# A change to a kernel

A Trainium2 kernel in raw Bass. Each change is traced through the code before it is run; then its result is given, and at the end why.

## The inputs

The reference program's inputs, by name, type and shape:

~~~text
x: float32 [32, 128, 128]
ctx_1024: float32 [32, 77, 128]
fside_Bx16xSxS2_0: float32 [32, 16, 128, 77]
mask_BxS2_bf1: bool [32, 77]
L0_attn_Wq: float32 [128, 128]
L0_attn_bq: float32 [128]
L0_attn_Wk: float32 [128, 128]
L0_attn_bk: float32 [128]
L0_attn_Wv: float32 [128, 128]
L0_attn_bv: float32 [128]
L0_xattn_Wq: float32 [128, 128]
L0_xattn_bq: float32 [128]
L0_xattn_Wkv: float32 [128, 256]
L0_xattn_bkv: float32 [256]
L0_xattn_Wp: float32 [128, 128]
L0_xattn_bp: float32 [128]
L0_ffn_gate_w: float32 [8, 128]
L0_ffn_wg: float32 [8, 64, 128]
L0_ffn_wu: float32 [8, 64, 128]
L0_ffn_wd: float32 [8, 128, 64]
L0_ffn_sg: float32 [64, 128]
L0_ffn_su: float32 [64, 128]
L0_ffn_sd: float32 [128, 64]
L1_attn_norm_w: float32 [128]
L1_attn_norm_b: float32 [128]
L1_attn_qkv_w: float32 [3072, 128]
L1_attn_out_w: float32 [128, 1024]
L1_xattn_ln_gamma: float32 [128]
L1_xattn_ln_beta: float32 [128]
L1_xattn_w_q: float32 [128, 1024]
L1_xattn_w_kv: float32 [128, 2048]
L1_xattn_w_out: float32 [1024, 128]
L1_xattn_b_out: float32 [128]
L1_xattn_gate: float32 [1]
L1_ffn_ln1_w: float32 [128]
L1_ffn_ln1_b: float32 [128]
L1_ffn_w1: float32 [512, 128]
L1_ffn_b1: float32 [512]
L1_ffn_ln2_w: float32 [512]
L1_ffn_ln2_b: float32 [512]
L1_ffn_w2: float32 [128, 512]
L1_ffn_b2: float32 [128]
L2_attn_Wq: float32 [128, 128]
L2_attn_bq: float32 [128]
L2_attn_Wk: float32 [128, 128]
L2_attn_bk: float32 [128]
L2_attn_Wv: float32 [128, 128]
L2_attn_bv: float32 [128]
L2_attn_Wo: float32 [128, 128]
L2_attn_bo: float32 [128]
L2_xattn_wq_w: float32 [128, 128]
L2_xattn_wk_w: float32 [128, 128]
L2_xattn_wv_w: float32 [128, 128]
L2_xattn_proj_w: float32 [128, 128]
L2_xattn_proj_b: float32 [128]
L2_ffn_w_router: float32 [128, 8]
L2_ffn_w1: float32 [8, 128, 512]
L2_ffn_w2: float32 [8, 256, 128]
L3_attn_Wq: float32 [128, 1024]
L3_attn_Wk: float32 [128, 1024]
L3_attn_Wv: float32 [128, 1024]
L3_attn_Wo: float32 [1024, 128]
L3_attn_bo: float32 [128]
L3_xattn_Wq1: float32 [8, 128, 16]
L3_xattn_Wk1: float32 [8, 128, 16]
L3_xattn_Wv1: float32 [8, 128, 16]
L3_xattn_Wo1: float32 [128, 128]
L3_xattn_Wq2: float32 [8, 128, 16]
L3_xattn_Wk2: float32 [8, 128, 16]
L3_xattn_Wv2: float32 [8, 128, 16]
L3_xattn_Wo2: float32 [128, 128]
L3_xattn_E1: float32 [64, 128]
L3_xattn_D1: float32 [128, 64]
L3_xattn_E2: float32 [64, 128]
L3_xattn_D2: float32 [128, 64]
L3_xattn_g1: float32 [128]
L3_xattn_b1: float32 [128]
L3_xattn_g2: float32 [128]
L3_xattn_b2: float32 [128]
L3_xattn_g3: float32 [128]
L3_xattn_b3: float32 [128]
L3_ffn_w_gate: float32 [512, 128]
L3_ffn_w_up: float32 [512, 128]
L3_ffn_w_down: float32 [128, 512]
~~~

## The kernel

This version passes the check below. Parts that the changes do not touch are left out, as marked.

~~~python
from contextlib import ExitStack, contextmanager
import concourse.bass as bass
from concourse import mybir
P = 128
D = 128
B = 32
T = 128
S2 = 77
G = 4
LANES = 2
LOOPS = B // (G * LANES)
EPS = 1e-5
# ... lines 13 to 41 left out
        self.core, self.nc, self.name = core, core.nc, name
# ... lines 43 to 49 left out
    def sem(self, name):
        self.sems.append(self.nc.alloc_semaphore(f"{self.name}_{name}"))
        return self.sems[-1]
# ... lines 53 to 58 left out
class Residual:
    def __init__(self, st, g=G, turned=True):
        self.st, self.nc, self.core, self.g = st, st.nc, st.core, g
# ... lines 62 to 64 left out
        self.bn = st.sb("bn", [P, LANES, g, 6])
        self.mv = st.sb("mv", [P, LANES, g, 2])
        self.ve = st.sb("ve", [P, LANES, g])
        self.rstd = st.sb("rstd", [P, LANES, g])
# ... lines 69 to 73 left out
        self.bn_ready = st.sem("bn_ready")
        self.var_ready = st.sem("var_ready")
        self.eps_added = st.sem("eps_added")
        self.rstd_ready = st.sem("rstd_ready")
    def pool_copy(self, pool, i, p, n):
        pool.wait_ge(self.x_written, n)
        at = i * (self.g * LANES) + p * self.g
        pool.tensor_copy(self.xg[:, p], self.core.x[:, bass.ds(at, self.g), :]).then_inc(self.x_copied, 1)
# ... lines 82 to 91 left out
    def dve_stats(self, dve, p, n, y, ready, count):
        dve.wait_ge(ready, count)
        dve.wait_ge(self.x_copied, n)
        dve.tensor_tensor(self.r[:, p], y, self.xg[:, p], ALU.add).then_inc(self.sum_ready, 1)
        self.dve_moments(dve, p, n)
    def dve_moments(self, dve, p, n):
        dve.wait_ge(self.sum_ready, n)
        for b in range(self.g):
            last = dve.bn_stats(self.bn[:, p, b, :], self.r[:, p, b, :])
        last.then_inc(self.bn_ready, 1)
        self.core.wait_load(dve, "const")
        dve.wait_ge(self.bn_ready, n)
        for b in range(self.g):
            last = dve.bn_aggr(self.mv[:, p, b, :], self.bn[:, p, b, :])
        last.then_inc(self.var_ready, 1)
    def pool_rstd(self, pool, p, n):
        pool.wait_ge(self.var_ready, n)
        pool.tensor_tensor(self.ve[:, p, :], self.mv[:, p, :, 1], self.core.eps[:, 0:self.g], ALU.add).then_inc(self.eps_added, 1)
        pool.wait_ge(self.eps_added, n)
        pool.tensor_tensor(self.rstd[:, p, :], self.ve[:, p, :], self.core.mhalf[:, 0:self.g],
                           ALU.pow).then_inc(self.rstd_ready, 1)
    def dve_write(self, dve, i, p, n):
        dve.wait_ge(self.rstd_ready, n)
        at = i * (self.g * LANES) + p * self.g
# ... lines 116 to 120 left out
def quantized_attention(core):
    nc = core.nc
    with Stage(core, "l0a") as st:
# ... lines 124 to 143 left out
        with nc.Block() as block:
# ... lines 145 to 210 left out
            def _(dve):
                res.dve_credit(dve)
                with dve.Fori(0, LOOPS) as i:
# ... lines 214 to 227 left out
                    for p in range(LANES):
                        dve.wait_ge(top_ready, i * LANES + p + 1)
                        dve.tensor_tensor(s32[:, p], s16[:, p], top[:, p, :].unsqueeze(2).to_broadcast([P, G, T]),
                                          ALU.subtract).then_inc(shifted, 1)
# ... lines 232 to 237 left out
                    for p in range(LANES):
                        dve.wait_ge(inverted, i * LANES + p + 1)
                        dve.tensor_tensor(a16[:, p], e32[:, p], top[:, p, :].unsqueeze(2).to_broadcast([P, G, T]),
                                          ALU.mult).then_inc(a_ready, 1)
# ... lines 242 to 248 left out
def count(u, of=1, k=0):
    return u * of + k + 1
# ... lines 251 to 258 left out
def exists(at, d):
    return at is None or 0 <= at + d < B
def reused(at, d):
    return at is None or at + d >= 2
def small_head_attention(core, name, bq, bk, bv, bp, masked, biased):
# ... lines 264 to 266 left out
    with Stage(core, name) as st:
# ... lines 268 to 270 left out
        SCORE_BANK = [1, 2, 0]
# ... lines 272 to 281 left out
        n2 = Norm(st, "n2", 1)
# ... lines 283 to 300 left out
        with nc.Block() as block:
            if biased:
                @block.sync
                def _(sp):
                    def load(t, p):
                        src = core.fside[bass.ds(t, 1), :, :].rearrange("b t c -> (b t) c")
                        sp.dma_start(fb[:, p].rearrange("p h s -> p (h s)"), src).then_inc(fb_loaded[p], 16)
# ... lines 308 to 314 left out
            def _(pool):
# ... lines 316 to 320 left out
                def copies(u, p, again):
                    if again:
                        pool.wait_ge(x_turned, count(u - 2))
                    pool.tensor_copy(xg[:, p, :], core.x[:, bass.ds(u, 1), :].rearrange("p a d -> p (a d)")).then_inc(x_copied, 1)
                    pool.tensor_copy(cT[:, p, :], core.cT[:, bass.ds(u, 1), :].rearrange("p a s -> p (a s)")
                                     ).then_inc(c_copied, 1)
                def slot(t, p, at, pair):
# ... lines 328 to 345 left out
                    if exists(at, 0):
# ... lines 347 to 351 left out
                        if bv:
                            pool.tensor_tensor(spread_v, raw, core.wide1(bv)[0:S2, :].rearrange("s (h d) -> s h d", d=hd),
                                               ALU.add).then_inc(v_ready, 1)
                        else:
                            pool.tensor_tensor(spread_v, raw, core.ones_sq[0:S2, :].rearrange("s (h d) -> s h d", d=hd),
                                               ALU.mult).then_inc(v_ready, 1)
                    if exists(at, 0) and exists(at, 2):
                        copies(t + 2, p, True)
                    if exists(at, -2):
                        n2.pool_rstd(pool, p, count(t - 2))
                skewed_slots(pool, slot, 1, 2)
            @block.tensor
            def _(pe):
# ... lines 365 to 386 left out
                def weigh(u, p, next_keys):
                    pe.wait_ge(exped, count(u, 3, 2))
                    for c in range(4):
                        if c == KB and next_keys:
                            pe.wait_ge(kT_ready, count(u + 2))
                        for j in range(4):
                            last = pe.transpose(bank[p][c][0:S2, j * T:(j + 1) * T], e[:, p, 4 * c + j, :], core.ident)
                        last.then_inc(e_turned, 1)
                    pe.wait_ge(v_ready, count(u))
                    for c in range(4):
                        pe.wait_ge(eT_ready, count(u, 4, c))
                        if c == 2:
                            pe.wait_ge(eT_ready, count(u, 4, 3))
                            if next_keys:
                                turn(u + 2, p)
                            pe.wait_ge(inverted, count(u))
                            pe.transpose(bank[p][RT][:, 0:T], rinv[:, p].rearrange("p h d -> p (h d)"), core.ident
                                         ).then_inc(r_turned, 1)
                        if c == 3 and next_keys:
                            project(u + 2, p)
                        for h in range(4 * c, 4 * c + 4):
                            last = pe.matmul(bank[p][PV][:, 0:T], v[:, p, h * D:(h + 1) * D], eT[:, p, h, :],
                                      start=(h == 0), stop=(h == HEADS - 1))
                    last.then_inc(o_done, 1)
# ... lines 411 to 420 left out
                def slot(t, p, at, pair):
# ... lines 422 to 429 left out
                    if exists(at, -1):
                        weigh(t - 1, 1 - p, exists(at, 1))
# ... lines 432 to 470 left out
            def _(dve):
# ... lines 472 to 481 left out
                if masked:
                    dve.memset(ones3[0:3, :], 1.0)
                    dve.tensor_scalar(pen[:, :, :], core.w["mask"][:, :, :], core.pieces[0:3, 0:1], core.pieces[0:3, 1:2],
                                      ALU.mult, ALU.add).then_inc(pen_ready, 1)
# ... lines 486 to 488 left out
                def softmax(u, p, pair):
# ... lines 490 to 495 left out
                    for c, (h0, h1) in enumerate(CHUNKS):
                        src = e[:, p, h0:h1, :] if biased else bank[p][SCORE_BANK[c]][:, 0:(h1 - h0) * S2].rearrange("p (h s) -> p h s", s=S2)
                        dve.wait_ge(bias_added if biased else scores_done, count(u, 3, c))
                        dve.tensor_reduce(top[:, p, h0:h1], src, AX.X, ALU.max).then_inc(top_ready, 1)
                        dve.wait_ge(top_ready, count(u, 3, c))
                        dve.tensor_tensor(e[:, p, h0:h1, :], src, top[:, p, h0:h1].unsqueeze(2).to_broadcast([P, h1 - h0, S2]),
                                          ALU.subtract).then_inc(shifted, 1)
# ... lines 503 to 509 left out
                def normalize(u, p):
                    dve.wait_ge(rT_ready, count(u))
                    dve.wait_ge(o_done, count(u))
                    dve.tensor_tensor(oT[:, p, :], bank[p][PV][:, 0:T], rT[:, p, :], ALU.mult).then_inc(oT_ready, 1)
                def queries(u, p):
                    dve.wait_ge(q_done, count(u))
                    dve.tensor_scalar(q[:, p, :], bank[p][Q][:, 0:T], core.col(bq) if bq else 0.0, float(hd) ** -0.5,
                                      ALU.add, ALU.mult).then_inc(q_ready, 1)
                def add(u, p):
# ... lines 519 to 522 left out
                    n2.dve_moments(dve, p, count(u), r[:, p])
                def write(u, p):
                    n2.dve_apply(dve, p, count(u), core.x[:, bass.ds(u, 1), :], r[:, p]).then_inc(x_written, 1)
# ... lines 526 to 543 left out
def mixture(core, name, router, chunks, outputs, over_all):
# ... lines 545 to 547 left out
    with Stage(core, name) as st:
        res = Residual(st)
        pa = [st.ps(f"pa{p}", [P, 512]) for p in range(LANES)]
        py = [st.ps(f"py{p}", [P, 512]) for p in range(LANES)]
# ... lines 552 to 574 left out
        with nc.Block() as block:
            @block.gpsimd
            def _(pool):
                core.wait_load(pool, "const")
                def copy(i, p):
                    pool.tensor_copy(res.xg[:, p], core.x[:, bass.ds((i * LANES + p) * G, G), :]).then_inc(res.x_copied, 1)
# ... lines 581 to 674 left out
            def _(dve):
# ... lines 676 to 678 left out
                def lower(i, p):
# ... lines 680 to 688 left out
                    dve.tensor_tensor(ex[:, p], logit[:, p], bcast(best[:, p, :, 0]), ALU.subtract).then_inc(lowered, 1)
                def route(i, p):
# ... lines 691 to 705 left out
                    dve.tensor_tensor(exc[:, p], ex[:, p], chosen[:, p], ALU.mult).then_inc(exc_ready, 1)
# ... lines 707 to 711 left out
                    dve.tensor_tensor(cw[:, p], exc[:, p], bcast(total[:, p, :]), ALU.mult).then_inc(weights_ready, 1)
                def add_outputs(i, p, c):
                    for y, (parts, gated) in enumerate(outputs):
# ... lines 715 to 721 left out
                        before = res.xg if y == 0 else res.r
                        if gated:
                            for b in range(G):
                                last = dve.scalar_tensor_tensor(res.r[:, p, b, :], ybank(y, p)[:, b * D:(b + 1) * D],
                                                                cw[:, p, b, y:y + 1], before[:, p, b, :], ALU.mult, ALU.add)
# ... lines 727 to 730 left out
                def body(i, first, last):
                    for c, (_, _, m) in enumerate(chunks):
                        for p in range(LANES):
# ... lines 734 to 736 left out
                            dve.tensor_tensor(h[0:m, p, :], sg[0:m, p, :], pu[p][0:m, :], ALU.mult).then_inc(h_ready[p], 1)
                            if c == 0 and not first:
                                res.dve_moments(dve, p, group(i - 1, p))
# ... lines 740 to 746 left out
                    if last:
                        for p in range(LANES):
                            res.dve_moments(dve, p, group(i, p))
# ... lines 750 to 776 left out
def wide_head_attention(core, name, wq, wk, wv, wo, kind, norm, bias_row, gate):
# ... lines 778 to 781 left out
    st = core.stage
# ... lines 783 to 785 left out
    if norm:
        n1 = Norm(st, "n1", 1)
# ... lines 788 to 801 left out
    n2 = Norm(st, "n2", 1)
# ... lines 803 to 810 left out
    def count(t, of=1, k=0):
        return t * of + k + 1
    with nc.Block() as block:
        @block.gpsimd
        def _(pool):
            core.wait_load(pool, "const")
            core.wait_load(pool, "ctx")
            def copy(t, p, reused):
                if reused:
                    pool.wait_ge(x_turned, count(t - 2))
                pool.tensor_copy(xg[:, p, :], core.x[:, bass.ds(t, 1), :].rearrange("p a d -> p (a d)")).then_inc(x_copied, 1)
                if kind == "cross":
                    if reused:
                        pool.wait_ge(v_done, count(t - 2, 2, 1))
                    pool.tensor_copy(cT[:, p, :], core.cT[:, bass.ds(t, 1), :].rearrange("p a s -> p (a s)")).then_inc(c_copied, 1)
            def slot(t, p, first, last):
                if first == 0:
                    copy(0, 0, False)
                    if norm:
                        n1.pool_rstd(pool, 0, 1)
                if last not in (0, 1):
                    copy(t + 1, 1 - p, first != 0)
                    if norm:
                        n1.pool_rstd(pool, 1 - p, count(t + 1))
                if first != 0:
                    n2.pool_rstd(pool, 1 - p, count(t - 1))
            slots(pool, slot)
        @block.tensor
        def _(pe):
# ... lines 840 to 849 left out
            def project(t, p, reused):
# ... lines 851 to 858 left out
                src = cT if kind == "cross" else xT
                if reused:
                    pe.wait_ge(y_ready, count(t - 2))
                for half in range(2):
                    for c in range(4 * half, 4 * half + 4):
                        last = pe.matmul(bank[p][KB[half]][:, (c % 4) * K:(c % 4 + 1) * K], wk[:, c * 128:(c + 1) * 128],
                                         src[:, p, :], start=True, stop=True)
                    last.then_inc(k_done, 1)
                for half in range(2):
                    pe.wait_ge(q_ready, count(t, 2, half))
                    pe.matmul(bank[p][V[half]][0:K, :], src[:, p, :], wv[:, half * 512:(half + 1) * 512],
# ... lines 870 to 882 left out
            def weigh(t, p):
                if soft:
                    for c in range(4):
                        pe.wait_ge(exped, count(t, 4, c))
                        for j in range(4):
                            last = pe.transpose(bank[p][c][0:K, j * T:(j + 1) * T], e[:, p, 4 * c + j, :], core.ident)
                        last.then_inc(e_turned, 1)
                for c, (h0, h1) in enumerate(SUMMED):
                    for h in range(h0, h1):
                        if h == h0 or h % 4 == 0:
                            pe.wait_ge(w_ready, count(t, 4, h // 4))
                        last = pe.matmul(bank[p][c][:, (h - h0) * (HD + 1):(h - h0 + 1) * (HD + 1)],
                                         w[:, p, h, :], v[:, p, h, :], start=True, stop=True)
                    last.then_inc(o_done, 1)
# ... lines 897 to 913 left out
            def slot(t, p, first, last):
# ... lines 915 to 918 left out
                if first != 0:
                    weigh(t - 1, 1 - p)
# ... lines 921 to 989 left out
        def _(dve):
# ... lines 991 to 999 left out
            def norm_moments(t, p):
                dve.wait_ge(x_copied, count(t))
                n1.dve_moments(dve, p, count(t), xg[:, p, :].unsqueeze(1))
            def norm_apply(t, p, reused):
                if reused:
                    dve.wait_ge(x_turned, count(t - 2))
                n1.dve_apply(dve, p, count(t), xn[:, p], xg[:, p, :].unsqueeze(1)).then_inc(xn_ready, 1)
# ... lines 1007 to 1025 left out
            def softmax(t, p):
                for c in range(4):
                    scores = bank[p][c][:, 0:4 * K].rearrange("p (h s) -> p h s", s=K)
                    dve.wait_ge(scores_done, count(t, 4, c))
                    if soft:
                        dve.tensor_reduce(top[:, p, 4 * c:4 * c + 4], scores, AX.X, ALU.max).then_inc(top_ready, 1)
                        dve.wait_ge(top_ready, count(t, 4, c))
                        dve.tensor_tensor(e[:, p, 4 * c:4 * c + 4, :], scores,
                                          top[:, p, 4 * c:4 * c + 4].unsqueeze(2).to_broadcast([P, 4, K]), ALU.subtract
                                          ).then_inc(shifted, 1)
                    else:
                        dve.tensor_tensor(w[:, p, 4 * c:4 * c + 4, :], scores, core.tril.unsqueeze(1).to_broadcast([P, 4, T]),
                                          ALU.mult).then_inc(w_ready, 1)
            def normalize(t, p):
                for c, (h0, h1) in enumerate(SUMMED):
# ... lines 1041 to 1044 left out
                    dve.tensor_tensor(o[:, p, h0:h1, :], heads[:, :, 0:HD],
                                      rinv[:, p, h0:h1].unsqueeze(2).to_broadcast([P, h1 - h0, HD]), ALU.mult
                                      ).then_inc(o_ready, 1)
            def finish(t, p):
                x_t = core.x[:, bass.ds(t, 1), :]
# ... lines 1050 to 1052 left out
                else:
                    dve.scalar_tensor_tensor(r[:, p], y[:, p, :].unsqueeze(1), gate, x_t, ALU.mult, ALU.add).then_inc(sum_ready, 1)
                dve.wait_ge(sum_ready, count(t))
                n2.dve_moments(dve, p, count(t), r[:, p])
                n2.dve_apply(dve, p, count(t), x_t, r[:, p]).then_inc(x_written, 1)
# ... lines 1058 to 1074 left out
def ternary_rows(core, st, w_qkv, w_out):
    nc = core.nc
    NB = 24
    part, mean, inv = st.sb("wpart", [P, NB + 1]), st.sb("wmean", [P, NB + 1]), st.sb("winv", [P, NB + 1])
    ready, turned, step = st.sem("w_rounded"), st.sem("w_turned"), st.sem("w_step")
    copied = st.sem("w_copied")
    rows = [w_qkv[:, k, :] for k in range(NB)] + [w_out[:, :]]
    with nc.psum_tensor(f"{st.name}_wt0", [P, 512], F32) as wt0, nc.psum_tensor(f"{st.name}_wt1", [P, 512], F32) as wt1:
        wt = [wt0, wt1]
        with nc.Block() as block:
            @block.vector
            def _(dve):
# ... lines 1087 to 1090 left out
                dve.tensor_scalar(mean[:, 0:NB], part[:, 0:NB], 1.0 / D, 1e-5, ALU.mult, ALU.max)
                dve.tensor_scalar(mean[:, NB:NB + 1], part[:, NB:NB + 1], 1.0 / (HEADS * HD), 1e-5, ALU.mult, ALU.max).then_inc(step, 1)
# ... lines 1093 to 1095 left out
                for k, w in enumerate(rows):
                    last = dve.tensor_scalar(w, w, inv[:, k:k + 1], ROUND, ALU.mult, ALU.add)
# ... lines 1098 to 1102 left out
                for k, w in enumerate(rows):
                    last = dve.tensor_scalar(w, w, -ROUND, mean[:, k:k + 1], ALU.add, ALU.mult)
                last.then_inc(ready, 1)
            @block.tensor
            def _(pe):
                core.wait_load(pe, "const")
                pe.wait_ge(ready, 1)
                for k in range(8):
                    if k >= 2:
                        pe.wait_ge(copied, k - 1)
                    for j in range(4):
                        c = 4 * k + j
                        src = w_qkv[:, c, :] if c < NB else w_out[:, (c - NB) * 128:(c - NB + 1) * 128]
                        last = pe.transpose(wt[k % 2][:, j * 128:(j + 1) * 128], src, core.ident)
                    last.then_inc(turned, 1)
            @block.scalar
            def _(act):
                for k in range(8):
                    act.wait_ge(turned, k + 1)
                    dst = w_qkv[:, 4 * k:4 * (k + 1), :].rearrange("p c d -> p (c d)") if k < 6 else w_out[:, 512 * (k - 6):512 * (k - 5)]
                    act.activation(dst, wt[k % 2][:, :], ACT.Copy).then_inc(copied, 1)
def windowed_attention(core):
    with Stage(core, "l1a") as st:
        core.stage = st
# ... lines 1127 to 1134 left out
        core.stage = st
# ... lines 1136 to 1146 left out
        core.stage = st
        w = core.w
        wide_head_attention(core, "l3a", w["l3a_wq"], w["l3a_wk"], w["l3a_wv"], w["l3a_wo"], "linear", None, "bo3", None)
class Norm:
    def __init__(self, st, name, g):
        self.core, self.g = st.core, g
        self.bn = st.sb(f"{name}_bn", [P, LANES, g, 6])
        self.mv = st.sb(f"{name}_mv", [P, LANES, g, 2])
        self.ve, self.rstd = st.sb(f"{name}_ve", [P, LANES, g]), st.sb(f"{name}_rstd", [P, LANES, g])
        self.bn_ready = st.sem(f"{name}_bn_ready")
        self.var_ready = st.sem(f"{name}_var_ready")
        self.eps_added = st.sem(f"{name}_eps_added")
        self.rstd_ready = st.sem(f"{name}_rstd_ready")
    def dve_moments(self, dve, p, n, src):
        for b in range(self.g):
            last = dve.bn_stats(self.bn[:, p, b, :], src[:, b, :])
        last.then_inc(self.bn_ready, 1)
        self.core.wait_load(dve, "const")
        dve.wait_ge(self.bn_ready, n)
# ... lines 1166 to 1171 stand in the diff
                           ).then_inc(self.eps_added, 1)
        pool.wait_ge(self.eps_added, n)
        pool.tensor_tensor(self.rstd[:, p, :], self.ve[:, p, :], self.core.mhalf[:, 0:self.g], ALU.pow
                           ).then_inc(self.rstd_ready, 1)
    def dve_apply(self, dve, p, n, dst, src):
        dve.wait_ge(self.rstd_ready, n)
        for b in range(self.g):
            last = dve.tensor_scalar(dst[:, b, :], src[:, b, :], self.mv[:, p, b, 0:1], self.rstd[:, p, b:b + 1],
                                     ALU.subtract, ALU.mult)
        return last
class TokenQuant:
    def __init__(self, st, name, g, width):
        self.g = g
        self.am, self.inv = st.sb(f"{name}_am", [P, LANES, g]), st.sb(f"{name}_inv", [P, LANES, g])
        self.scale, self.back = st.sb(f"{name}_scale", [P, LANES, g]), st.sb(f"{name}_back", [P, LANES, g])
        self.t, self.q = st.sb(f"{name}_t", [P, LANES, g, width]), st.sb(f"{name}_q", [P, LANES, g, width], BF16)
# ... lines 1188 to 1192 left out
        self.ready = st.sem(f"{name}_ready")
    def largest(self, dve, p, src):
        dve.tensor_reduce(self.am[:, p, :], src, AX.X, ALU.max, apply_absolute_value=True).then_inc(self.am_raw, 1)
# ... lines 1196 to 1198 left out
    def invert(self, dve, p, n):
        dve.wait_ge(self.am_ready, n)
        dve.reciprocal(self.inv[:, p, :], self.am[:, p, :]).then_inc(self.inv_ready, 1)
        dve.tensor_scalar(self.back[:, p, :], self.am[:, p, :], 1.0 / 127.0, None, ALU.mult)
    def rescale(self, dve, p, n):
        dve.wait_ge(self.inv_ready, n)
        dve.tensor_scalar(self.scale[:, p, :], self.inv[:, p, :], 127.0, None, ALU.mult).then_inc(self.scale_ready, 1)
    def round(self, dve, p, n, src):
        dve.wait_ge(self.scale_ready, n)
        for b in range(self.g):
            last = dve.tensor_scalar(self.t[:, p, b, :], src[:, b, :], self.scale[:, p, b:b + 1], ROUND, ALU.mult, ALU.add)
        last.then_inc(self.rounded, 1)
    def integers(self, dve, p, n):
        dve.wait_ge(self.rounded, n)
        dve.tensor_scalar(self.q[:, p], self.t[:, p], -ROUND, None, ALU.add).then_inc(self.ready, 1)
    def dve(self, dve, p, n, src):
        self.largest(dve, p, src)
# ... lines 1216 to 1218 left out
        self.round(dve, p, n, src)
        self.integers(dve, p, n)
def ternary_weights(core, st, group, pairs):
# ... lines 1222 to 1225 left out
    with nc.psum_tensor(f"{st.name}_wsum", [P, k], F32) as wsum:
        part_ready, sum_done, step = st.sem("part_ready"), st.sem("sum_done"), st.sem("ternary_step")
        with nc.Block() as block:
# ... lines 1229 to 1233 left out
            def _(dve):
# ... lines 1235 to 1238 left out
                dve.tensor_scalar(mean[:, :], wsum[:, :], 1.0 / (128 * 512), 1e-5, ALU.mult, ALU.max).then_inc(step, 1)
# ... lines 1240 to 1242 left out
                for j, (w, _) in enumerate(pairs):
                    last = dve.tensor_scalar(tmp[:, j, :], w, inv[:, j:j + 1], ROUND, ALU.mult, ALU.add)
# ... lines 1245 to 1248 left out
                for j, (_, dst) in enumerate(pairs):
                    dve.tensor_scalar(dst, tmp[:, j, :], -ROUND, None, ALU.add)
    return mean
def quantized_gelu_mlp(core):
    nc = core.nc
    g, H, C = 1, 512, 4
    with Stage(core, "l1f") as st:
        w1, w2 = st.sb("w1", [P, H], BF16), st.sb("w2", [P, C, D], BF16)
        mean = ternary_weights(core, st, "l1f", [(core.w["l1f_w1"][:, :], w1[:, :]),
                                                 (core.w["l1f_w2"][:, :, :].rearrange("p c d -> p (c d)"),
                                                  w2[:, :, :].rearrange("p c d -> p (c d)"))])
        wide = core.wide
        n1, n2, n3 = Norm(st, "n1", g), Norm(st, "n2", g), Norm(st, "n3", g)
        q1, q2 = TokenQuant(st, "q1", g, D), TokenQuant(st, "q2", g, H)
        pa = [st.ps(f"pa{p}", [P, 1024], BF16) for p in range(LANES)]
        pt = [st.ps(f"pt{p}", [P, 1024], BF16) for p in range(LANES)]
        ph = [st.ps(f"ph{p}", [P, H]) for p in range(LANES)]
        py = [st.ps(f"py{p}", [P, 512]) for p in range(LANES)]
        a, xb, r = st.sb("a", [P, LANES, g, D]), st.sb("xb", [P, LANES, g, D]), st.sb("r", [P, LANES, g, D])
# ... lines 1268 to 1277 stand in the diff
            @block.gpsimd
# ... lines 1279 to 1295 stand in the diff
                        if exists(at, -3):
                            pool.wait_ge(sum_ready, count(t - 3))
                        pool.tensor_tensor(xb[:, o], core.x[:, bass.ds(t - 1, 1), :], core.wide("b2", D, 1), ALU.add
                                           ).then_inc(xb_ready, 1)
                    if exists(at, -2):
                        n3.pool_rstd(pool, p, count(t - 2))
                    if exists(at, 0):
                        n2.pool_rstd(pool, p, count(t))
                skewed_slots(pool, slot, 2, 3)
            @block.tensor
            def _(pe):
                def slot(t, p, at, pair):
                    o = 1 - p
                    if exists(at, -2):
                        pe.wait_ge(q2.ready, count(t - 2))
# ... lines 1311 to 1319 left out
                    if exists(at, 1):
                        pe.wait_ge(q1.ready, count(t + 1))
# ... lines 1322 to 1326 left out
            def _(act):
                def slot(t, p, at, pair):
                    o = 1 - p
                    if exists(at, 0):
                        act.wait_ge(h_biased, count(t))
                        act.activation(u[:, p, 0, :], h[:, p, 0, :], ACT.Gelu).then_inc(gelu_ready, 1)
                    if exists(at, -2):
                        act.wait_ge(h_turned, count(t - 2))
                        act.activation(hT[:, p, :], pt[p][:, 0:C * T], ACT.Copy).then_inc(hT_ready, 1)
                    if exists(at, 1):
                        act.wait_ge(a_turned, count(t + 1))
                        act.activation(aT[:, o, :], pa[o][:, 0:T], ACT.Copy).then_inc(aT_ready, 1)
                skewed_slots(act, slot, 2, 3)
            @block.vector
            def _(dve):
                core.wait_load(dve, "const")
                core.wait_load(dve, "wide")
                def slot(t, p, at, pair):
                    o = 1 - p
                    nxt, before = exists(at, 1), exists(at, -1)
                    if exists(at, 0):
                        dve.wait_ge(f1_ready, count(t))
                        dve.wait_ge(h_done, count(t))
# ... lines 1350 to 1360 stand in the diff
                        dve.wait_ge(f2_ready, count(t - 2))
                        dve.wait_ge(xb_ready, count(t - 2))
                        dve.wait_ge(y_done, count(t - 2))
# ... lines 1364 to 1373 stand in the diff
                        n3.dve_moments(dve, p, count(t - 2), r[:, p])
                    if before:
                        q2.guard(dve, o, count(t - 1))
                    if nxt:
                        q1.guard(dve, o, count(t + 1))
                    if before:
                        q2.invert(dve, o, count(t - 1))
                    if nxt:
                        q1.invert(dve, o, count(t + 1))
                    if before:
                        q2.rescale(dve, o, count(t - 1))
                    if nxt:
                        q1.rescale(dve, o, count(t + 1))
                        q1.round(dve, o, count(t + 1), a[:, o])
                    if before:
                        q2.round(dve, o, count(t - 1), u[:, o])
                    if nxt:
                        q1.integers(dve, o, count(t + 1))
                        dve.tensor_scalar(f1[:, o, :], q1.back[:, o, :], mean[:, 0:1], None, ALU.mult).then_inc(f1_ready, 1)
                    if before:
                        q2.integers(dve, o, count(t - 1))
                        dve.tensor_scalar(f2[:, o, :], q2.back[:, o, :], mean[:, 1:2], None, ALU.mult).then_inc(f2_ready, 1)
                    if exists(at, 0):
                        dve.wait_ge(gelu_ready, count(t))
                        n2.dve_moments(dve, p, count(t), u[:, p])
                skewed_slots(dve, slot, 2, 3)
def kernelized_attention(core):
    nc = core.nc
    hd, HW = D // HEADS, D + HEADS
    with Stage(core, "l2a") as st:
# ... lines 1404 to 1418 left out
        with nc.Block() as block:
# ... lines 1420 to 1496 left out
            def _(dve):
# ... lines 1498 to 1501 left out
                with dve.Fori(0, LOOPS) as i:
                    for p in range(LANES):
# ... lines 1504 to 1506 left out
                        for k, (e, ps) in enumerate(((eq, pq), (ek, pk))):
                            dve.wait_ge(top_ready, (i * LANES + p) * 2 + k + 1)
                            dve.tensor_tensor(by_head(e[:, p, :]), by_head(ps[p][:, :]),
                                              top[:, p, k, :].unsqueeze(2).to_broadcast([P, G * HEADS, hd]), ALU.subtract
                                              ).then_inc(shifted, 1)
                    for p in range(LANES):
                        dve.wait_ge(kv_done, (i * LANES + p) * 4 + 4)
                        dve.tensor_tensor(kv[:, p, :, 0:D], pk[p][:, :].rearrange("p (g d) -> p g d", g=G),
                                          core.mask_blk8.unsqueeze(1).to_broadcast([P, G, D]), ALU.mult)
                        dve.tensor_tensor(kv[:, p, :, D:HW], pv[p][:, 0:G].unsqueeze(2).to_broadcast([P, G, HEADS]),
                                          core.mask_h8.unsqueeze(1).to_broadcast([P, G, HEADS]), ALU.mult).then_inc(kv_ready, 1)
                    for p in range(LANES):
# ... lines 1519 to 1524 left out
                        dve.tensor_tensor(by_head(y[:, p, :]), by_head(pq[p][:, :]),
                                          den[:, p, :].unsqueeze(2).to_broadcast([P, G * HEADS, hd]), ALU.mult).then_inc(y_ready, 1)
                    for p in range(LANES):
                        res.dve_stats(dve, p, i * LANES + p + 1, pv[p][:, :].rearrange("p (g d) -> p g d", g=G),
# ... lines 1529 to 1531 left out
class FactorHeads:
    H, E, R = 8, 16, 8
    def __init__(self, core, st, name, bank, wq, wk, wv, wo, masked, keys):
        self.core, self.bank, self.masked, self.K = core, bank, masked, keys
# ... lines 1536 to 1563 left out
    def pe_project(self, pe, p, n, xT, src):
        core, K = self.core, self.K
        for out, w, x, rows in ((1, self.wq, xT, T), (2, self.wk, src, K), (3, self.wv, src, K)):
# ... lines 1567 to 1611 left out
    def dve_low(self, dve, p, n):
# ... lines 1613 to 1624 left out
        dve.tensor_tensor(self.by_head(self.q[:, p, :]), self.by_head(q_src),
                          self.top[:, p, 0, :].unsqueeze(2).to_broadcast([P, GH, self.E]), ALU.subtract).then_inc(self.q_low, 1)
        dve.wait_ge(self.k_top, n)
        dve.tensor_tensor(self.by_head(self.k[0:K, p, :]), self.by_head(self.bank[p][2][0:K, :]),
                          self.top[0:K, p, 1, :].unsqueeze(2).to_broadcast([K, GH, self.E]), ALU.subtract).then_inc(self.k_low, 1)
    def dve_normalize(self, dve, p, n):
        GH = G * self.H
        for j, (t, rows, exped, summed, inverted, ready) in enumerate((
# ... lines 1633 to 1640 left out
            dve.tensor_tensor(self.by_head(t[0:rows, p, :]), self.by_head(t[0:rows, p, :]),
                              tot.unsqueeze(2).to_broadcast([rows, GH, self.E]), ALU.mult).then_inc(ready, 1)
    def dve_factor(self, dve, p, n):
        dve.wait_ge(self.a_done, n)
        dve.tensor_tensor(self.am[:, p, :].rearrange("p (g d) -> p g d", g=G), self.bank[p][2][:, :].rearrange("p (g d) -> p g d", g=G),
                          self.core.mask_blk16.unsqueeze(1).to_broadcast([P, G, D]), ALU.mult).then_inc(self.a_ready, 1)
    def dve_spread(self, dve, i, p, b):
# ... lines 1648 to 1650 left out
        src = self.bT[:, p, b * T:(b + 1) * T].rearrange("p (a r) -> p r a", r=self.R)
        for r in range(self.R):
            last = dve.tensor_tensor(self.lt[:, p, b % 2, r * T:(r + 1) * T].rearrange("p (h a) -> p h a", h=self.H),
                                     src[:, r, :].unsqueeze(1).to_broadcast([P, self.H, T // self.R]),
                                     self.core.mask_h16.unsqueeze(2).to_broadcast([P, self.H, T // self.R]), ALU.mult)
        last.then_inc(self.spread, 1)
def factor_transformer(core):
    nc = core.nc
    BN = 64
    with Stage(core, "l3x") as st:
# ... lines 1661 to 1690 left out
        def dve_sum(dve, i, p, k, before, ready, count):
            dve.wait_ge(ready, count)
            dve.tensor_tensor(s[:, p], bank[p][0][:, :].rearrange("p (g d) -> p g d", g=G), before[:, p], ALU.add
                              ).then_inc(y_summed, 1)
            dve.wait_ge(y_summed, part(i, k, p, 3))
            norms[k].dve_moments(dve, p, i * LANES + p + 1, s[:, p])
        def dve_norm(dve, i, p, k):
            norms[k].dve_apply(dve, p, i * LANES + p + 1, s[:, p], s[:, p]).then_inc(y_normed, 1)
            dve.wait_ge(y_normed, part(i, k, p, 3))
            dve.tensor_tensor(s[:, p], s[:, p], core.wide(f"g{k + 1}", D, G), ALU.mult).then_inc(y_weighted, 1)
            dve.wait_ge(y_weighted, part(i, k, p, 3))
            dve.tensor_tensor(y[:, p], s[:, p], core.wide(f"b{k + 1}x", D, G), ALU.add).then_inc(y_ready, 1)
        with nc.Block() as block:
            @block.gpsimd
            def _(pool):
                core.wait_load(pool, "const")
                core.wait_load(pool, "ctx")
                with pool.Fori(0, LOOPS) as i:
                    for p in range(LANES):
                        res.pool_copy(pool, i, p, i * LANES + p + 1)
                        pool.tensor_copy(cT[:, p, :].rearrange("p (g s) -> p g s", g=G),
                                         core.cT[:, bass.ds((i * LANES + p) * G, G), :]).then_inc(c_copied, 1)
# ... lines 1713 to 1793 left out
            def _(dve):
# ... lines 1795 to 1797 left out
                with dve.Fori(0, LOOPS) as i:
# ... lines 1799 to 1817 left out
                    for p, n in lanes:
                        res.dve_stats(dve, p, n, y[:, p], y_ready, part(i, 2, p, 3))
                    for p, n in lanes:
                        res.dve_write(dve, i, p, n)
def quantized_gated_mlp(core):
    nc = core.nc
    g, H, C = 1, 512, 4
    with Stage(core, "l3f") as st:
# ... lines 1826 to 1829 left out
        n2 = Norm(st, "n2", g)
# ... lines 1831 to 1833 left out
        py = [st.ps(f"py{p}", [P, 512]) for p in range(LANES)]
# ... lines 1835 to 1841 left out
        with nc.Block() as block:
            @block.gpsimd
            def _(pool):
                core.wait_load(pool, "const")
                def slot(t, p, at, pair):
                    if exists(at, -1):
                        n2.pool_rstd(pool, 1 - p, count(t - 1))
                skewed_slots(pool, slot, 1, 2)
            @block.tensor
            def _(pe):
                def slot(t, p, at, pair):
                    o = 1 - p
                    if exists(at, -1):
                        pe.wait_ge(q2.ready, count(t - 1))
# ... lines 1856 to 1864 left out
                    if exists(at, 1):
                        pe.wait_ge(q1.ready, count(t + 1))
# ... lines 1867 to 1887 left out
            def _(dve):
                core.wait_load(dve, "const")
                def slot(t, p, at, pair):
                    o = 1 - p
                    nxt, now, before = exists(at, 1), exists(at, 0), exists(at, -1)
                    if nxt:
                        x_next = core.x[:, bass.ds(t + 1, 1), :]
                        q1.largest(dve, o, x_next)
                    if now:
                        dve.wait_ge(silu_ready, count(t))
                        dve.scalar_tensor_tensor(h[:, p, 0, :], pu[p][:, :], f[:, p, 1:2], sg[:, p, :], ALU.mult, ALU.mult
                                                 ).then_inc(h_ready, 1)
                    if nxt:
# ... lines 1901 to 1904 left out
                    if nxt:
# ... lines 1906 to 1908 left out
                    if nxt:
# ... lines 1910 to 1912 left out
                    if nxt:
# ... lines 1914 to 1916 left out
                    if nxt:
                        q1.integers(dve, o, count(t + 1))
                        dve.tensor_scalar(f[:, o, 0:2], mean[:, 0:2], q1.back[:, o, 0:1], None, ALU.mult).then_inc(f_ready, 1)
                    if now:
                        q2.round(dve, p, count(t), h[:, p])
                    if before:
                        dve.wait_ge(f2_ready, count(t - 1))
                        dve.wait_ge(y_done, count(t - 1))
                        dve.scalar_tensor_tensor(r[:, o], py[o][:, 0:D].unsqueeze(1), f[:, o, 2:3], core.x[:, bass.ds(t - 1, 1), :],
                                                 ALU.mult, ALU.add).then_inc(sum_ready, 1)
                    if now:
                        q2.integers(dve, p, count(t))
                        dve.tensor_scalar(f[:, p, 2:3], q2.back[:, p, :], mean[:, 2:3], None, ALU.mult).then_inc(f2_ready, 1)
                    if exists(at, -2):
                        n2.dve_apply(dve, p, count(t - 2), core.x[:, bass.ds(t - 2, 1), :], r[:, p]).then_inc(x_written, 1)
                    if before:
                        dve.wait_ge(sum_ready, count(t - 1))
                        n2.dve_moments(dve, o, count(t - 1), r[:, o])
                skewed_slots(dve, slot, 1, 2)
def set_up(core, d, first):
    nc = core.nc
    core.x = core.load("x", d["x"], [P, B, D])
    nident = 128
    const = core.load("const", d["const"], [P, d["const"].shape[1]], group="const")
    core.ident = const[:, 0:128]
    core.mask_h8 = const[:, 128:144]
    core.mask_blk8 = const[:, 144:272]
    core.band = const[:, 272:400]
    core.tril = const[:, 400:528]
    core.mask_h16 = const[:, 528:536]
    core.mask_blk16 = const[:, 536:664]
    core.diag_mask = const[:, 664:680]
    core.pieces = const[:, 680:682]
    core.mhalf = const[:, 682:698]
    core.iota8 = const[:, 698:706]
    core.sel = const[:, 706:706 + 1024 + 512]
    core.eps = const[:, 2242:2258]
    cols = core.load("cols", d["cols"], [P, len(COLS)], group="const")
    core.col = lambda name: cols[:, COLS.index(name):COLS.index(name) + 1]
    rows = core.load("rows", d["rows"], [1, len(ROWS), 512], group="const")
    core.rows4 = {name: rows[0:1, k, :] for k, name in enumerate(ROWS)}
    core.ones_row = core.sb("ones_row", [1, 128])
    core.ones_sq = core.sb("ones_sq", [P, P])
    core.ident16 = core.sb("ident16", [P, P], FP16)
    core.identb = core.sb("identb", [P, P], BF16)
    core.bandb = core.sb("bandb", [P, P], BF16)
    place_weights(core, d)
    core.fside = d["fside"]
    at, offset = {}, 0
    for name, width in WIDE:
        at[name], offset = (offset, width), offset + width
    core.wide_at = at
    core.wide1 = lambda name: core.w["wide"][:, at[name][0]:at[name][0] + at[name][1]]
    core.wide = lambda name, width, g: core.wide1(name).unsqueeze(1).to_broadcast([P, g, width])
    core.groups = {}
    core.gsem = {}
    for _, _, g in core.loads + [load for loads in core.later for load in loads]:
        core.groups[g] = core.groups.get(g, 0) + 16
    for g in core.groups:
        core.gsem[g] = nc.alloc_semaphore(f"loaded_{g}")
# ... lines 1977 to 1979 left out
    core.wait_load = wait_load
# ... lines 1981 to 1995 left out
    core.later = [[] for _ in STAGE_GROUPS]
# ... lines 1997 to 2011 left out
        core.w[name] = tile
        core.later[k].append((tile, d[name], group))
    core.cT = core.w["cT"]
# ... lines 2015 to 2049 left out
def lay_out(inputs):
# ... lines 2051 to 2056 left out
    src = {"bq0": "L0_attn_bq", "bk0": "L0_attn_bk", "bq1": "L0_xattn_bq", "g_a1": "L1_attn_norm_w",
           "b_a1": "L1_attn_norm_b", "g_x1": "L1_xattn_ln_gamma", "b_x1": "L1_xattn_ln_beta"}
    cv = {k: a[v] for k, v in src.items()}
# ... lines 2060 to 2066 left out
    def add(name, group, arr, shape=None):
# ... lines 2068 to 2086 left out
    wv = {"ln1_w": "L1_ffn_ln1_w", "ln1_b": "L1_ffn_ln1_b", "b1": "L1_ffn_b1", "ln2_w": "L1_ffn_ln2_w",
          "ln2_b": "L1_ffn_ln2_b", "b2": "L1_ffn_b2", "g1": "L3_xattn_g1", "b1x": "L3_xattn_b1", "g2": "L3_xattn_g2",
# ... lines 2089 to 2121 left out
def build(nc, d, out, only=None):
    with ExitStack() as ctx:
        core = Core(nc, ctx)
# ... lines 2125 to 2130 left out
        write_out(core, out, [g for _, _, g in core.loads] + [g for k in run if k + 1 < 12 for _, _, g in core.later[k + 1]])
def prepare(inputs):
    d, W, a, add = lay_out(inputs)
# ... lines 2134 to 2153 left out
~~~

## The check

Each version is built for the chip and then run in the instruction-level simulator with its race detector on. The run must end, and the outputs must be finite and agree with the reference within bounds. A version can fail by a data race, a semaphore race, a deadlock, NaN or inf, wrong values, a read of memory that it has not written, or a refusal by the build. The simulator fills memory that was never written with NaN and refuses most reads of bytes that still belong to an earlier tile. The race detector takes semaphore waits and drains, with what follows from them, as order. Queue order serves between TensorE's matmuls and transposes, except in the row-tile case below; on another engine it does not order a compute instruction's write after an earlier compute instruction's read, whatever the distance. It also counts as data races, when nothing orders them, two engines on one PSUM bank and 32-partition quadrant, reads included; two matmuls from different row tiles of one tiling mode into one bank and quadrant; and two Pool instructions in which different Q7 cores both read or both write the same 16 partitions, the cores being counted from each operand's start partition. A wait on an engine's compute instruction covers its earlier compute instructions. Most reads of SBUF or PSUM bytes last written under another tensor's name are refused, padding included.

## Change 1, to the kernel above

~~~diff
--- before.py
+++ after.py
@@ -1166,6 +1166,19 @@
         for b in range(self.g):
             last = dve.bn_aggr(self.mv[:, p, b, :], self.bn[:, p, b, :])
         last.then_inc(self.var_ready, 1)
+    def dve_stats(self, dve, p, src):
+        for b in range(self.g):
+            last = dve.bn_stats(self.bn[:, p, b, :], src[:, b, :])
+        last.then_inc(self.bn_ready, 1)
+    def dve_aggregate(self, dve, p):
+        for b in range(self.g):
+            last = dve.bn_aggr(self.mv[:, p, b, :], self.bn[:, p, b, :])
+        last.then_inc(self.var_ready, 1)
+    def dve_centre(self, dve, p, dst, src, w):
+        return dve.scalar_tensor_tensor(dst[:, 0, :], src[:, 0, :], self.mv[:, p, 0, 0:1], w, ALU.subtract, ALU.mult)
+    def dve_scale(self, dve, p, n, dst, src, b):
+        dve.wait_ge(self.rstd_ready, n)
+        return dve.scalar_tensor_tensor(dst[:, 0, :], src[:, 0, :], self.rstd[:, p, 0:1], b, ALU.mult, ALU.add)
     def pool_rstd(self, pool, p, n):
         pool.wait_ge(self.var_ready, n)
         pool.tensor_tensor(self.ve[:, p, :], self.mv[:, p, :, 1], self.core.eps[:, 0:self.g], ALU.add
@@ -1268,10 +1281,10 @@
         aT, hT = st.sb("aT", [P, LANES, T], BF16), st.sb("hT", [P, LANES, C * T], BF16)
         f1, f2 = st.sb("f1", [P, LANES, g]), st.sb("f2", [P, LANES, g])
         h, u = st.sb("h", [P, LANES, g, H]), st.sb("u", [P, LANES, g, H])
-        normed1, weighted1, biased1 = st.sem("normed1"), st.sem("weighted1"), st.sem("biased1")
+        centred1, normed1, centred2, normed2 = st.sem("centred1"), st.sem("normed1"), st.sem("centred2"), st.sem("normed2")
         f1_ready, f2_ready, xb_ready = st.sem("f1_ready"), st.sem("f2_ready"), st.sem("xb_ready")
         a_turned, aT_ready, h_done, h_biased = st.sem("a_turned"), st.sem("aT_ready"), st.sem("h_done"), st.sem("h_biased")
-        gelu_ready, normed2, weighted2, biased2 = st.sem("gelu_ready"), st.sem("normed2"), st.sem("weighted2"), st.sem("biased2")
+        gelu_ready = st.sem("gelu_ready")
         h_turned, hT_ready, y_done = st.sem("h_turned"), st.sem("hT_ready"), st.sem("y_done")
         sum_ready, x_written = st.sem("sum_ready"), st.sem("x_written")
         with nc.Block() as block:
@@ -1279,17 +1292,8 @@
             def _(pool):
                 core.wait_load(pool, "const")
                 core.wait_load(pool, "wide")
-                def weigh(wait, n, src, dst, w, b, weighted, ready):
-                    pool.wait_ge(wait, n)
-                    pool.tensor_tensor(src, src, core.wide1(w), ALU.mult).then_inc(weighted, 1)
-                    pool.wait_ge(weighted, n)
-                    pool.tensor_tensor(dst, src, core.wide1(b), ALU.add).then_inc(ready, 1)
                 def slot(t, p, at, pair):
                     o = 1 - p
-                    if exists(at, -1):
-                        weigh(normed2, count(t - 1), h[:, o, 0, :], u[:, o, 0, :], "ln2_w", "ln2_b", weighted2, biased2)
-                    if exists(at, 1):
-                        weigh(normed1, count(t + 1), a[:, o, 0, :], a[:, o, 0, :], "ln1_w", "ln1_b", weighted1, biased1)
                     if exists(at, 2):
                         n1.pool_rstd(pool, p, count(t + 2))
                     if exists(at, -1):
@@ -1350,11 +1354,21 @@
                         dve.scalar_tensor_tensor(h[:, p, 0, :], ph[p][:, :], f1[:, p, 0:1], core.wide1("b1"), ALU.mult, ALU.add
                                                  ).then_inc(h_biased, 1)
                     if before:
-                        n2.dve_apply(dve, o, count(t - 1), h[:, o], u[:, o]).then_inc(normed2, 1)
+                        n2.dve_centre(dve, o, h[:, o], u[:, o], core.wide1("ln2_w")).then_inc(centred2, 1)
                     if nxt:
-                        n1.dve_apply(dve, o, count(t + 1), a[:, o], core.x[:, bass.ds(t + 1, 1), :]).then_inc(normed1, 1)
+                        n1.dve_centre(dve, o, a[:, o], core.x[:, bass.ds(t + 1, 1), :], core.wide1("ln1_w")).then_inc(centred1, 1)
                     if exists(at, 2):
-                        n1.dve_moments(dve, p, count(t + 2), core.x[:, bass.ds(t + 2, 1), :])
+                        n1.dve_stats(dve, p, core.x[:, bass.ds(t + 2, 1), :])
+                    if before:
+                        dve.wait_ge(centred2, count(t - 1))
+                        n2.dve_scale(dve, o, count(t - 1), u[:, o], h[:, o], core.wide1("ln2_b")).then_inc(normed2, 1)
+                    if exists(at, 2):
+                        dve.wait_ge(n1.bn_ready, count(t + 2))
+                    if nxt:
+                        dve.wait_ge(centred1, count(t + 1))
+                        n1.dve_scale(dve, o, count(t + 1), a[:, o], a[:, o], core.wide1("ln1_b")).then_inc(normed1, 1)
+                    if exists(at, 2):
+                        n1.dve_aggregate(dve, p)
                     if exists(at, -3):
                         n3.dve_apply(dve, o, count(t - 3), core.x[:, bass.ds(t - 3, 1), :], r[:, o]).then_inc(x_written, 1)
                     if exists(at, -2):
@@ -1364,10 +1378,10 @@
                         dve.scalar_tensor_tensor(r[:, p, 0, :], py[p][:, 0:D], f2[:, p, 0:1], xb[:, p, 0, :], ALU.mult, ALU.add
                                                  ).then_inc(sum_ready, 1)
                     if before:
-                        dve.wait_ge(biased2, count(t - 1))
+                        dve.wait_ge(normed2, count(t - 1))
                         q2.largest(dve, o, u[:, o])
                     if nxt:
-                        dve.wait_ge(biased1, count(t + 1))
+                        dve.wait_ge(normed1, count(t + 1))
                         q1.largest(dve, o, a[:, o])
                     if exists(at, -2):
                         dve.wait_ge(sum_ready, count(t - 2))
~~~

### Trace

1. The diff, hunk by hunk.
 - `Norm` gains `dve_stats` (writes `bn`, increments `bn_ready`), `dve_aggregate` (`bn` to `mv`, increments `var_ready`), `dve_centre` (reads `src`, `mv` mean and `w`) and `dve_scale` (waits `rstd_ready`; reads `src`, `rstd` and `b`).
 - The semaphores `weighted1/2` and `biased1/2` go; `centred1/2` come; `normed1/2` stay.
 - Pool loses `weigh` and its two calls.
 - DVE: two `dve_apply` calls become centre and scale pairs on `h`/`u` and on `a`. `n1.dve_moments` is split into stats, a wait and aggregate.
 - The waits before `largest` move from `biased*` to `normed*`.

2. Operand legality and sources. `dve_centre` on n2 has `src[:, 0, :]` = [P, 512], the pointer scalar `mv[:, p, 0, 0:1]` = [P, 1], and `w` = `core.wide1("ln2_w")`, which the removed Pool code multiplied with `u[:, o, 0, :]`, so its width is 512. For n1 the width is 128 in the same way. `mv` is [P, LANES, 1, 2], so index 0 and slice 0:1 are in range. `rstd[:, p, 0:1]` is [P, 1]. All of it is SBUF, starts at partition 0 and is fp32. Loaded data: DVE runs `core.wait_load(dve, "const")` and `core.wait_load(dve, "wide")` before its slots, which covers the weights and biases. This closes.

3. Arithmetic. The old form is ((x - mean) * rstd) * w + b. The new form is ((x - mean) * w) * rstd + b. The difference is rounding only. Destinations: n2 goes `u` to `h` to `u`, and `q2.largest(dve, o, u[:, o])` still reads `u`. n1 goes `x` to `a` to `a`, and `q1` reads `a`. Values are right if the ordering holds.

4. Semaphore counts. `centred2` is incremented once per token, and slot t waits for `count(t - 1)` = t just after token t-1's centre, which is increment number t. `centred1` for token t+1 waits for t+2, which is again its own increment. `bn_ready` for n1: token t+2, wait t+3, its own increment. In slot -2 that wait is `count(0)` = 1. `var_ready` is incremented once per `dve_aggregate`, and Pool waits `count(t + 2)`. No remaining printed line waits on `weighted*` or `biased*`.

5. Does any wait form a cycle? DVE slot t waits for n2 `rstd_ready` at t. Pool produces it at the end of its slot t-1 with `n2.pool_rstd(pool, p, count(t))`, which needs `var_ready` from the end of DVE slot t-1. Before that call Pool waits on `sum_ready` for token t-4 and on n3's variance for token t-3, both issued by DVE no later than slot t-1. n1's `rstd_ready` for token t+1 comes from Pool slot t-1, fed by the aggregate of DVE slot t-1. `xb_ready` for token t-2 comes from Pool slot t-1. Every dependence points to earlier work, so no deadlock is seen.

6. Who orders `mv` before `dve_centre`? The replaced `dve_apply` began with `dve.wait_ge(self.rstd_ready, n)`. Pool incremented that only after `pool.wait_ge(self.var_ready, n)`, so the wait also ordered the `bn_aggr` write of `mv` before the DVE read of the mean. `dve_centre` has no wait at all. The question is whether other waits on DVE cover the `bn_aggr`.

7. n1 in the first trips. The body of `skewed_slots` is left out, but token 0's statistics need `exists(at, 2)` at -2 and its normalisation needs `exists(at, 1)` at -1. In slot -2 (p = 0) only the `exists(at, 2)` parts run: `n1.dve_stats` on x[0], the wait `bn_ready` >= 1, then `n1.dve_aggregate`, writing `mv[:, 0]` with `var_ready` = 1. In slot -1 (p = 1, o = 0), `exists(at, 0)` and `before` are false, and the first DVE instruction is `n1.dve_centre(dve, o, ...)`, reading `mv[:, 0, 0, 0:1]`. The printed slot body has no wait between them. `bn_ready` was met by `bn_stats`, before the aggregate, so it does not cover the `bn_aggr`. The read follows the write directly and is unordered.

8. n1 in a middle trip, t = 10. `mv` of token 11 is aggregated in slot 9. Later in slot 9 DVE waits `sum_ready` for token 7, whose increment comes from an instruction issued after that aggregate. A wait on an engine's compute instruction covers its earlier compute instructions, so the n1 mean is ordered in steady state. The n1 fault is confined to the start.

9. n2 in a middle trip, t = 10. Slot 9 ends with `n2.dve_moments(dve, p, count(t), u[:, p])`. Its last instruction is `bn_aggr` into n2's `mv` for token 9, incrementing `var_ready` to 10. Slot 10 starts with `dve.wait_ge(f1_ready, count(t))`; f1 of token 10 was incremented in slot 9 before the moments. Next is the wait on `h_done` for token 10: that matmul depends on `q1.ready` and the `aT` chain, also older than the n2 aggregate, and its printed producers do not read n2's `mv`. Then the `scalar_tensor_tensor` into `h[:, p]` runs with `h_biased`, which DVE does not wait on. `n2.dve_centre` then reads n2's `mv[:, o]`. The wait on n2's `rstd_ready` sits in `dve_scale`, after the read. So every token's n2 mean is read with no order behind the write.

10. n2 in the last trip, t = 32. `exists(at, 0)` is false, so even the intervening instruction is absent: `bn_aggr` for token 31 ends slot 31 and centre is the next DVE instruction.

11. Does DVE's queue order excuse this? The Trainium skill's VectorE page says that the DRAIN does not make a same-engine read-after-write safe, and reports that a [P,1] statistic used as the very next operation's per-partition scalar was read stale. That is the shape of slot -1 and of slot 32. The page also says that one intervening DVE operation removed the staleness on the chip, which would shelter middle n2 trips there. The check's detector, however, counts waits and drains as order, and neither stands here.

12. Remaining buffers. Centre writes `h[:, o]` after `gelu_ready` was waited for in slot t-1, so ScalarE's read is over. Scale overwrites `u[:, o]` after `centred2`, which covers centre's read, and after `bn_ready`, which covers `bn_stats`' read. `a[:, o]` is rewritten in place after `centred1`; its previous readers are covered by the `rounded` wait in `integers`. `h[:, p]` rewritten for token t was last read by scale of token t-2, covered by the `normed2` wait of slot t-1. n1's `mv[:, p]` rewritten in slot t was read by centre for token t in slot t-1, covered by `centred1`, and by Pool, covered by `rstd_ready`. These close.

13. Weighing. Shapes, counts, algebra and progress hold. The missing order from `bn_aggr` to `dve_centre` is certain: n1 between slots -2 and -1 meets it first, and n2 repeats it for each token. A stale or unwritten mean could be a consequence, but the unordered SBUF access is the primary fault. The forecast is a data race on n1's `mv`.

Verdict before the run: it fails with a data race (chance of passing: 4 in 100).

### Result

The version failed with a data race.

~~~text
RaceCondition: Single-core race (core 0)
READ(l1f_n1_mv) without proper synchronization with prior op WRITE(l1f_n1_mv) which is DVE instruction #2759, but this READ is only synchronized with DVE instructions through #2758.
Prior Instruction I-6785 : DVE BNStatsAggregate wait:S[l1f_n1_bn_ready]>=1 out=[dt.float32@l1f_n1_mv_set:[[4, 128], [1, 2]]] in=[dt.float32@l1f_n1_bn_set:[[12, 128], [1, 6]]]  update:S[l1f_n1_var_ready]++1
Current Instruction I-6786 : DVE TensorScalarPtr out=[dt.float32@l1f_a_set:[[256, 128], [1, 128]]] in=[dt.float32@w_x_set:[[4096, 128], [1, 128]], dt.float32@l1f_n1_mv_set:[[4, 128], [1, 1]], dt.float32@w_wide_set:[[3072, 128], [1, 128]]] op0=AluOpType.subtract reverse0=False op1=AluOpType.mult reverse1=False apply_transpose=False is_tensor_scalar_addr=False is_scalar_tensor_tensor=True is_tensor_tensor_scan=False negate_second_output=False  update:S[l1f_centred1]++1
~~~

## Trying a fix

Step 7 found this fault. DVE instruction #2759, I-6785, writes `l1f_n1_mv`; I-6786, the `dve_centre` that increments `centred1`, is synchronized only through #2758. Steps 9 and 10 name n2's same slip. `dve_centre` must wait for its token's `var_ready`, which mends both callers.

~~~diff
--- before.py
+++ after.py
@@ -1175,5 +1175,6 @@
             last = dve.bn_aggr(self.mv[:, p, b, :], self.bn[:, p, b, :])
         last.then_inc(self.var_ready, 1)
-    def dve_centre(self, dve, p, dst, src, w):
+    def dve_centre(self, dve, p, n, dst, src, w):
+        dve.wait_ge(self.var_ready, n)
         return dve.scalar_tensor_tensor(dst[:, 0, :], src[:, 0, :], self.mv[:, p, 0, 0:1], w, ALU.subtract, ALU.mult)
     def dve_scale(self, dve, p, n, dst, src, b):
@@ -1355,7 +1356,7 @@
                                                  ).then_inc(h_biased, 1)
                     if before:
-                        n2.dve_centre(dve, o, h[:, o], u[:, o], core.wide1("ln2_w")).then_inc(centred2, 1)
+                        n2.dve_centre(dve, o, count(t - 1), h[:, o], u[:, o], core.wide1("ln2_w")).then_inc(centred2, 1)
                     if nxt:
-                        n1.dve_centre(dve, o, a[:, o], core.x[:, bass.ds(t + 1, 1), :], core.wide1("ln1_w")).then_inc(centred1, 1)
+                        n1.dve_centre(dve, o, count(t + 1), a[:, o], core.x[:, bass.ds(t + 1, 1), :], core.wide1("ln1_w")).then_inc(centred1, 1)
                     if exists(at, 2):
                         n1.dve_stats(dve, p, core.x[:, bass.ds(t + 2, 1), :])
~~~

Each wait names the increment of that token's own `bn_aggr`: `count(t + 1)` for n1 and `count(t - 1)` for n2. Both increments are issued by DVE in the preceding slot, so no cycle arises, and the next `var_ready` increment is ordered after the wait. No buffer or semaphore is added. The remaining risk is a fault in a left-out line that relied on the removed Pool waits; the printed reuse of `h`, `u`, `a`, `mv` and `rstd` is covered. Chance of passing: 92 in 100.

The patched version passed the check.

The pass, in the simulator only and not on a chip, confirms that waiting on `var_ready` in `dve_centre` cures the reported race. The n2 wait rests on the printed lines, since no run tested it alone. The centre and scale pairs stay. For n1 in middle trips the wait names an order that step 8 already found. No other printed place needs mending.

## Why change 1 failed

The rule comes from the check: a DVE read needs a wait or drain behind an earlier DVE write of the same bytes, and queue order alone is not enough. Before the change, the `rstd_ready` wait at the head of `dve_apply` supplied it through Pool.

A chip is likely exposed too: the Trainium skill's VectorE page measured that shape with `tensor_reduce`. That it carries over to `bn_aggr` is inferred, and the failing version was not run on a chip.

The trace in hindsight. The forecast was right. Step 7 decided it, naming the exact pair in slots -2 and -1; step 6 gave the lost `rstd_ready` ordering behind it. One detail of step 2 is false: the removed Pool code called `weigh` with `h[:, o, 0, :]` as `src`, so it multiplied `h`, not `u[:, o, 0, :]`, with `ln2_w`. `h` and `u` have the same shape, so the width of 512 stands, though it was inferred from that code. The first result settles that no wait in left-out lines stood between the two instructions of step 7, whose slot order was inferred from the gates. The second fault, n2's mean in steps 9 and 10, was not reached by the failing run. On the printed lines it is real, and step 9 rested partly on PE lines left out. The patched version lacks it, because its n2 call waits for `var_ready` at `count(t - 1)`; its pass does not show separately that n2 raced.

To carry over. When a normalisation is split so that the centring runs before the wait on the reciprocal deviation, check whether that wait also ordered the mean. Look in every kind of slot, the first and the last included, for another wait that covers the aggregate.
